# A change to a kernel

A Trainium2 kernel in raw Bass. Each change is traced through the code before it is run; then its result is given, and at the end why.

## The inputs

From the reference program:

~~~python
kernel_name = 'mk_seq_postln_d4_jaxref_r8_19e0b3'
~~~

The reference program's inputs, by name, type and shape:

~~~text
L0_attn_x: float32 [16, 256, 128]
L0_attn_Wq: float32 [6, 128, 128]
L0_attn_bq: float32 [6, 128]
L0_attn_Wk: float32 [6, 128, 128]
L0_attn_bk: float32 [6, 128]
L0_attn_Wv: float32 [6, 128, 128]
L0_attn_bv: float32 [6, 128]
L0_attn_Wo: float32 [6, 128, 128]
L0_attn_bo: float32 [6, 128]
L0_attn_W1: float32 [6, 128, 512]
L0_attn_b1: float32 [6, 512]
L0_attn_W2: float32 [6, 512, 128]
L0_attn_b2: float32 [6, 128]
L0_attn_ln1_g: float32 [6, 128]
L0_attn_ln1_b: float32 [6, 128]
L0_attn_ln2_g: float32 [6, 128]
L0_attn_ln2_b: float32 [6, 128]
L0_attn_lnf_g: float32 [128]
L0_attn_lnf_b: float32 [128]
L0_ffn_shared_w1: float32 [512, 128]
L0_ffn_shared_w2: float32 [128, 512]
L0_ffn_experts_w1: float32 [8, 512, 128]
L0_ffn_experts_w2: float32 [8, 128, 512]
L0_ffn_gate_w: float32 [8, 128]
L1_attn_p20_decay_log: float32 [64]
L1_attn_p20_theta: float32 [64]
L1_attn_ctrl_W: float32 [128, 544]
L1_attn_ctrl_b: float32 [544]
L1_attn_p20c_W: float32 [128, 384]
L1_attn_qconv_w: float32 [128, 4]
L1_attn_kconv_w: float32 [128, 4]
L1_attn_vconv_w: float32 [128, 4]
L1_attn_mnorm_scale: float32 [8]
L1_attn_vnorm_scale: float32 [128]
L1_attn_ramp_logit: float32 [128]
L1_attn_out_W: float32 [256, 128]
L1_attn_out_b: float32 [128]
L1_ffn_w_gate: float32 [352, 128]
L1_ffn_w_up: float32 [352, 128]
L1_ffn_w_down: float32 [128, 352]
L2_attn_Wq: float32 [128, 128]
L2_attn_bq: float32 [128]
L2_attn_Wk: float32 [128, 32]
L2_attn_bk: float32 [32]
L2_attn_Wv: float32 [128, 32]
L2_attn_bv: float32 [32]
L2_attn_Wc: float32 [32, 64]
L2_attn_We: float32 [64, 32]
L2_attn_Wo: float32 [128, 128]
L2_attn_bo: float32 [128]
L2_attn_gamma: float32 [128]
L2_attn_beta: float32 [128]
L2_ffn_w1_w: float32 [512, 128]
L2_ffn_w1_s: float32 [512]
L2_ffn_w2_w: float32 [512, 128]
L2_ffn_w2_s: float32 [512]
L2_ffn_h1_w: float32 [512, 512]
L2_ffn_h1_s: float32 [512]
L2_ffn_h2_w: float32 [512, 512]
L2_ffn_h2_s: float32 [512]
L2_ffn_w3_w: float32 [128, 512]
L2_ffn_w3_s: float32 [128]
L3_attn_Wq: float32 [128, 128]
L3_attn_Wk: float32 [128, 128]
L3_attn_Wv: float32 [128, 128]
L3_attn_Wo: float32 [128, 128]
L3_ffn_w_freq_real: float32 [128, 128]
L3_ffn_w_freq_imag: float32 [128, 128]
L3_ffn_bias: float32 [128]
~~~

## The kernel

This version passes the check below. Parts that the changes do not touch are left out, as marked.

~~~python
from contextlib import ExitStack
import numpy as np
import concourse.bass as bass
from concourse import mybir
ALU = mybir.AluOpType
ACT = mybir.ActivationFunctionType
AX_X = mybir.AxisListType.X
F32 = mybir.dt.float32
BF16 = mybir.dt.bfloat16
U32 = mybir.dt.uint32
P = 128
SEQS, S, D = 16, 256, 128
TOKENS = SEQS * S
GROUP = 512
GROUPS = TOKENS // GROUP
TILES = GROUP // P
ds = bass.ds
# ... lines 18 to 20 left out
def norm_vector(c, dve, nth, rows, rows_ready):
    norm_statistics(c, dve, nth, rows, rows_ready)
    norm_apply(c, dve, nth, rows)
# ... lines 24 to 26 left out
        last = nc_v(c).bn_stats(c.stats[:, t, :], rows[:, t, :])
# ... lines 28 to 31 left out
        last = nc_v(c).bn_aggr(c.meanvar[:, t, :], c.stats[:, t, :])
# ... lines 33 to 38 left out
        last = nc_v(c).tensor_scalar(c.normed[:, t, :], rows[:, t, :], c.meanvar[:, t, 0:1], c.rstd[:, t:t + 1],
                                     ALU.subtract, ALU.mult)
# ... lines 41 to 43 left out
def norm_pool(c, pool, nth):
    pool.wait_ge(c.s_vareps, nth + 1)
    c.nc.gpsimd.tensor_tensor(c.rstd[:], c.vareps[:], c.minus_half[:], ALU.pow).then_inc(c.s_rstd, 1)
def norm_tensor(c, pe, nth):
    pe.wait_ge(c.s_done, nth + 1)
    pe.wait_ge(c.s_normed, nth + 1)
    for t in range(TILES):
        last = c.nc.tensor.transpose(c.turned[:, t * P:(t + 1) * P], c.normed[:, t, :], c.ident[:])
    last.then_inc(c.s_turned, 1)
def norm_scalar(c, act, nth, at, gain=None, bias=None):
    act.wait_ge(c.s_turned, nth + 1)
    if gain is None:
        c.nc.scalar.activation(c.H[:, at], c.turned[:], ACT.Copy).then_inc(c.s_done, 1)
    else:
        c.nc.scalar.activation(c.H[:, at], c.turned[:], ACT.Identity, bias=bias, scale=gain).then_inc(c.s_done, 1)
def fetch_group(c, pool, nth, i):
    pool.wait_ge(c.s_done, nth + 1)
    c.nc.gpsimd.tensor_copy(c.cur[:], c.H[:, ds(i * GROUP, GROUP)]).then_inc(c.s_cur, 1)
# ... lines 62 to 68 left out
def fft_mix(c, base):
    nc = c.nc
    with ExitStack() as ctx:
        def sem(n): return c.sem(n)
        W = load_stage(c, ctx, "s8")
        freq_t = ctx.enter_context(nc.sbuf_tensor("freq_t", [P, 2, P], F32))
        mix = ctx.enter_context(nc.sbuf_tensor("mix", [P, P], F32))
        s_a, s_at, s_m, s_mix, s_rows = sem("fft_a_ready"), sem("fft_at_ready"), sem("fft_m_ready"), sem("fft_mix_ready"), sem("fft_rows_ready")
        bank = c.bank
# ... lines 78 to 101 left out
                    last = nc.tensor.matmul(bank[4][:, t * P:(t + 1) * P], c.ones[0:1, 0:P], W["bias"][0:1], start=False, stop=True)
# ... lines 103 to 105 left out
        def _(dve):
# ... lines 107 to 111 left out
            rows = bank[4][:].rearrange("p (t d) -> p t d", t=TILES)
# ... lines 113 to 119 left out
HEADS, HD, HT = 16, 8, 4
VW = HD + 1
SEQ_G = GROUP // S
# ... lines 123 to 125 left out
class AttentionSems:
    def __init__(self, sem):
        self.s_proj, self.s_qev, self.s_kev = sem("proj_ready"), sem("q_moved"), sem("k_moved")
        self.s_vp, self.s_v = sem("vproj_ready"), sem("v_moved")
        self.s_p1, self.s_mx = sem("scores_ready"), sem("max_taken")
        self.s_negmax, self.s_negpad, self.s_expneg = sem("negmax_ready"), sem("negpad_ready"), sem("expneg_ready")
        self.s_nm, self.s_qaug = sem("negmax_turned"), sem("q_augmented")
        self.s_p2, self.s_e = sem("scores_t_ready"), sem("exp_ready")
        self.s_ot, self.s_o = sem("sums_moved"), sem("sums_turned")
        self.s_pv, self.s_u = sem("pv_ready"), sem("masked_sum_ready")
        self.s_num0, self.s_num, self.s_rec, self.s_att = sem("masked_scaled"), sem("num_ready"), sem("rec_ready"), sem("att_ready")
        self.s_att_t, self.s_att_tm = sem("att_turned"), sem("att_t_moved")
        self.s_rows = sem("rows_ready")
class Attention:
    def __init__(self, c, ctx, tag, causal):
        nc = c.nc
        def sb(n, shape, dt=F32): return ctx.enter_context(nc.sbuf_tensor(tag + n, shape, dt))
        self.c, self.causal = c, causal
        self.q = sb("q", [P, HT, GROUP])
        self.k = sb("k", [P, HT, 4, GROUP])
        self.v = sb("v", [P, TILES, HEADS, 32])
        self.o_t = sb("o_t", [P, HT, S])
        self.mx = sb("mx", [P, JT, HEADS])
        self.negmax = sb("negmax", [P, JT, HEADS])
        self.negpad = sb("negpad", [P, JT, HEADS, 32])
        self.expneg = sb("expneg", [P, JT, HEADS])
        self.e = sb("e", [P, 2, JT, 4, S])
        self.num = sb("num", [P, JT * HEADS, VW])
        self.rec = sb("rec", [P, JT * HEADS])
        self.att = sb("att", [P, TILES, D])
        self.att_t = sb("att_t", [P, GROUP])
        self.sems = c.attention_sems
        b = c.bank
        self.p1 = [b[0], b[1]]
        self.p2 = [c.psum[:, 1024:2048].rearrange("p (t q) -> p t q", t=HT), b[4].rearrange("p (t q) -> p t q", t=HT)]
        self.misc, self.o = b[5], b[6]
        self.both = c.psum[:, 3072:4096]
# ... lines 163 to 169 left out
        c, nc, W = self.c, self.c.nc, self.masks
# ... lines 171 to 196 left out
        c, nc, W = self.c, self.c.nc, self.masks
# ... lines 198 to 318 left out
    def core_scalar(self, act, n):
        nc = self.c.nc
        for s in range(SEQ_G):
# ... lines 322 to 333 left out
            nc.scalar.activation(self.o_t[:].rearrange("p t q -> p (t q)"), self.both, ACT.Copy).then_inc(self.sems.s_ot, 1)
    def rows_tensor(self, pe, n, wo, bias=None):
# ... lines 336 to 343 left out
        last.then_inc(self.sems.s_rows, 1)
    def rows_scalar(self, act, n):
        act.wait_ge(self.sems.s_att_t, n + 1)
        self.c.nc.scalar.activation(self.att_t[:], self.misc, ACT.Copy).then_inc(self.sems.s_att_tm, 1)
def init_attention(c, A, pool, s_init, s_zero):
    c.nc.gpsimd.memset(A.v[:], 0.0).then_inc(s_zero, 1)
    pool.wait_ge(s_zero, 1)
    c.nc.gpsimd.memset(A.v[:].rearrange("p t h v -> p (t h) v")[:, :, 0:1], 1.0)
    c.nc.gpsimd.memset(A.negpad[:], 0.0).then_inc(s_init, 1)
def rope_attention(c, base):
    nc = c.nc
    with ExitStack() as ctx:
        def sem(n): return c.sem("rope_" + n)
        W = load_stage(c, ctx, "s7")
        A = Attention(c, ctx, "rope_", causal=True)
        neg = ctx.enter_context(nc.sbuf_tensor("rope_neg", [P, 2, JT, 2, S], BF16))
        A.masks = {"negq": neg[:, 0], "negk": neg[:, 1], "floor": W["floor"]}
# ... lines 361 to 372 left out
        def _(pool):
            init_attention(c, A, pool, s_init, sem("values_zeroed"))
# ... lines 375 to 378 left out
        def _(pe):
            W.wait(pe)
            pe.wait_ge(s_init, 2)
            with pe.Fori(0, GROUPS) as i:
                pe.wait_ge(c.s_cur, i + (base + 1))
                for w in range(2):
                    for T in range(HT):
                        m = w * HT + T
                        if m >= 1:
                            pe.wait_ge((A.sems.s_qev, A.sems.s_kev)[(m - 1) // HT], (i + n0) * HT + ((m - 1) % HT + 1))
                        wt = W["wqk"].rearrange("p (w x t n) -> p w x t n", w=2, x=2, t=HT)
                        nc.tensor.matmul(A.o, wt[:, w, 0, T], c.cur[:], start=True, stop=True)
                        nc.tensor.matmul(A.misc, wt[:, w, 1, T], c.cur[:], start=True, stop=True).then_inc(A.sems.s_proj, 1)
                pe.wait_ge(A.sems.s_kev, (i + n0) * HT + HT)
                for t in range(TILES):
                    last = nc.tensor.matmul(A.o[:, t * P:(t + 1) * P], c.cur[:, t * P:(t + 1) * P], W["wv"], start=True, stop=True)
                last.then_inc(A.sems.s_vp, 1)
# ... lines 396 to 399 left out
        def _(dve):
# ... lines 401 to 403 left out
            rows = A.o.rearrange("p (t d) -> p t d", t=TILES)
            with dve.Fori(0, GROUPS) as i:
                for w in range(2):
                    for T in range(HT):
                        m = w * HT + T
                        dve.wait_ge(A.sems.s_proj, (i + n0) * (2 * HT) + (m + 1))
                        rot = W["rot"].rearrange("p (w x n) -> p w x n", w=2, x=2)
                        nc.vector.tensor_tensor(t1[:], A.o, rot[:, w, 0], ALU.mult).then_inc(s_straight, 1)
                        nc.vector.tensor_tensor(t2[:], A.misc, rot[:, w, 1], ALU.mult).then_inc(s_swapped, 1)
                        dve.wait_ge(s_straight, i * (2 * HT) + (m + 1))
                        dve.wait_ge(s_swapped, i * (2 * HT) + (m + 1))
                        if w == 0:
                            nc.vector.tensor_tensor(A.q[:, T], t1[:], t2[:], ALU.add).then_inc(A.sems.s_qev, 1)
                        else:
# ... lines 418 to 420 left out
                            for g in range(4):
                                last = nc.vector.tensor_scalar(A.k[:, T, g], t3[:], W["heads"][:, g:g + 1], None, ALU.mult)
                            last.then_inc(A.sems.s_kev, 1)
                        dve.wait_ge((A.sems.s_qev, A.sems.s_kev)[w], (i + n0) * HT + (T + 1))
                dve.wait_ge(A.sems.s_vp, i + (n0 + 1))
                nc.vector.tensor_copy(A.v[:].rearrange("p t h v -> p (t h) v")[:, :, 1:VW],
                                      A.o.rearrange("p (h d) -> p h d", d=HD)).then_inc(A.sems.s_v, 1)
                A.core_vector(dve, i + n0)
                norm_vector(c, dve, i + base, rows, (A.sems.s_rows, i + (n0 + 1)))
        @block.scalar
        def _(act):
            with act.Fori(0, GROUPS) as i:
                A.core_scalar(act, i + n0)
                A.rows_scalar(act, i + n0)
                norm_scalar(c, act, i + base, ds(i * GROUP, GROUP))
    return base + GROUPS
LAYERS = 6
# ... lines 438 to 443 left out
SLOTS = 4
def _bit_rows():
    bits = ((np.arange(S)[None, :] >> np.arange(BITS)[:, None]) & 1).astype(np.float32)
    q = np.tile(bits * -FAR, (1, HEADS))
    k = np.concatenate([np.tile(bits, (1, HEADS)), -np.ones((3, HEADS * S), np.float32)])
# ... lines 449 to 460 stand in the diff
        self.s_turned, self.s_done = sem(tag + "turned_ready"), sem(tag + "group_done")
    def move(self, act, n, bank):
        act.wait_ge(self.s_rows, n + 1)
        self.c.nc.scalar.activation(self.rows[:].rearrange("p t d -> p (t d)"), bank, ACT.Copy).then_inc(self.s_moved, 1)
    def statistics(self, dve, n):
        V = self.c.nc.vector
        dve.wait_ge(self.s_moved, n + 1)
        for t in range(TILES):
            last = V.bn_stats(self.stats[:, t, :], self.rows[:, t, :])
        last.then_inc(self.s_stats, 1)
        dve.wait_ge(self.s_stats, n + 1)
        V.memset(self.c.scratch[:], 0.0)
        for t in range(TILES):
            last = V.bn_aggr(self.meanvar[:, t, :], self.stats[:, t, :])
        last.then_inc(self.s_meanvar, 1)
        dve.wait_ge(self.s_meanvar, n + 1)
        V.tensor_scalar(self.vareps[:], self.meanvar[:, :, 1], 1e-5, None, ALU.add).then_inc(self.s_vareps, 1)
    def root(self, pool, n):
        pool.wait_ge(self.s_vareps, n + 1)
        self.c.nc.gpsimd.tensor_tensor(self.rstd[:], self.vareps[:], self.c.minus_half[:], ALU.pow).then_inc(self.s_rstd, 1)
    def apply(self, dve, n):
        dve.wait_ge(self.s_rstd, n + 1)
        for t in range(TILES):
            last = self.c.nc.vector.tensor_scalar(self.normed[:, t, :], self.rows[:, t, :], self.meanvar[:, t, 0:1],
                                                  self.rstd[:, t:t + 1], ALU.subtract, ALU.mult)
        last.then_inc(self.s_normed, 1)
    def turn(self, pe, n, bank):
        pe.wait_ge(self.s_normed, n + 1)
        for t in range(TILES):
            last = self.c.nc.tensor.transpose(bank[:, t * P:(t + 1) * P], self.normed[:, t, :], self.c.ident)
        last.then_inc(self.s_turned, 1)
    def back(self, act, n, bank, at, gain, bias):
        act.wait_ge(self.s_turned, n + 1)
        self.c.nc.scalar.activation(self.c.H[:, at], bank, ACT.Identity, bias=bias, scale=gain).then_inc(self.s_done, 1)
def encoder(c, base):
    nc = c.nc
    with ExitStack() as ctx:
        own = []
        def sem(n):
            own.append(nc.alloc_semaphore(name="enc_" + n))
            return own[-1]
        def sb(n, shape, dt=F32): return ctx.enter_context(nc.sbuf_tensor("enc_" + n, shape, dt))
        W = load_stage(c, ctx, "s1")
        LQ, LR = load_stage(c, ctx, "layerq0"), load_stage(c, ctx, "layerr0")
        qs, ks = sb("qs", [P, SLOTS, HEADS, S], BF16), sb("ks", [P, SLOTS, HEADS, S], BF16)
# ... lines 506 to 518 left out
        att, att_t = sb("att", [P, TILES, D]), sb("att_t", [P, GROUP])
        held = sb("held", [P, 2, 2, GROUP])
        hidden = sb("hidden", [P, 2, 4, GROUP])
        N1, N2 = Chain(c, sb, sem, "n1_"), Chain(c, sb, sem, "n2_")
# ... lines 523 to 529 left out
        s_fallen, s_u, s_masked = sem("fallen_ready"), sem("masked_sum_ready"), sem("masked_scaled")
        s_p2, s_e, s_pv = sem("scores_t_ready"), sem("exp_ready"), sem("pv_ready")
        s_ot, s_o, s_num, s_rec, s_att = sem("sums_moved"), sem("sums_turned"), sem("num_ready"), sem("rec_ready"), sem("att_ready")
# ... lines 533 to 539 stand in the diff
        p2 = [c.psum[:, 1024:2048].rearrange("p (g q) -> p g q", g=4), bank[4].rearrange("p (g q) -> p g q", g=4)]
# ... lines 541 to 546 stand in the diff
        def at(layer, per, k, nxt=0):
            return layer * per + (nxt * per + k)
        ctx.callback(nc.all_engine_barrier)
        ctx.callback(nc.clear_and_free_semaphores, own)
        def load(eng, layer, nxt, u):
            g, slot = u // SEQ_G, u % SLOTS
            eng.wait_ge(s_stored[g % 2], at(layer, 512, 128 * (g // 2 + 1), nxt))
            for b in range(3):
                rows = slice(3 * HD * b, 3 * HD * (b + 1))
                eng.dma_start(qs[rows, slot].rearrange("p h q -> p (h q)"),
                             c.params["q_pieces"][g, u % 2].rearrange("a (d h) c -> (a d) (h c)", h=HEADS)).then_inc(s_loaded[slot], 16)
                eng.dma_start(ks[rows, slot].rearrange("p h q -> p (h q)"),
# ... lines 559 to 561 left out
        def _(sp):
# ... lines 563 to 565 left out
            for slot in range(SLOTS):
                rows = lambda a: a[:].bitcast(mybir.dt.uint16)[:, slot].rearrange("p h q -> p (h q)")
                sp.dma_start(rows(qs)[PIECES:KEYED], c.params["q_bits"]).then_inc(s_rows_in, 16)
                sp.dma_start(rows(ks)[PIECES:SCORED], c.params["k_bits"]).then_inc(s_rows_in, 16)
# ... lines 570 to 592 left out
            def attend(layer, last):
# ... lines 594 to 598 left out
                if not last:
                    sp.dma_start(LQ.sb[:], c.params["layerq"][1:][ds(layer, 1)].rearrange("l p w -> p (l w)")).then_inc(LQ.sem, 16)
                    first(layer, 1)
                    sp.wait_ge(N2.s_done, at(layer, GROUPS, 2 * GROUPS))
                    sp.dma_start(LR.sb[:], c.params["layerr"][1:][ds(layer, 1)].rearrange("l p w -> p (l w)")).then_inc(LR.sem, 16)
# ... lines 604 to 607 left out
            sp.wait_ge(s_pv, LAYERS * SEQS * HT)
            sp.dma_start(x0, c.x_t).then_inc(s_x0, 16)
        @block.gpsimd
        def _(pool):
            G = nc.gpsimd
            none = no[:].broadcast_to([P, GROUP])
            nought = no[:].unsqueeze(2).broadcast_to([P, JT, HEADS])
            def cut_pieces(layer, nxt, g, w):
# ... lines 616 to 618 left out
                G.tensor_tensor(mid, rest[:, w], none, ALU.add).then_inc(s_mid, 1)
                pool.wait_ge(s_mid, n + 1)
                G.tensor_tensor(low, rest[:, w], mid, ALU.subtract).then_inc(s_low, 1)
            def cut_maxima(layer, nxt, u):
# ... lines 623 to 628 left out
                G.tensor_tensor(piece(0), full(top[:, u % 2]), nought, ALU.add).then_inc(s_cut0, 1)
                pool.wait_ge(s_cut0, n + 1)
                G.tensor_tensor(full(left[:]), full(top[:, u % 2]), piece(0), ALU.subtract).then_inc(s_left0, 1)
                pool.wait_ge(s_left0, n + 1)
                G.tensor_tensor(piece(1), full(left[:]), nought, ALU.add).then_inc(s_cut1, 1)
                pool.wait_ge(s_cut1, n + 1)
                G.tensor_tensor(piece(2), full(left[:]), piece(1), ALU.subtract).then_inc(s_cut2, 1)
            def hold(layer, half, g):
                if half == 0:
                    pool.wait_ge(LR.sem, at(layer, 16, 16))
                    pool.wait_ge(N2.s_done, at(layer, GROUPS, g + 1))
                else:
                    pool.wait_ge(N1.s_done, at(layer, GROUPS, g + 1))
                if g >= 2:
                    pool.wait_ge((N1, N2)[half].s_rows, at(layer, GROUPS, g - 1))
                bias = (LR["bo"], LR["b2"])[half]
                G.tensor_tensor(held[:, half, g % 2], c.H[:, grp(g)], bias.broadcast_to([P, GROUP]), ALU.add).then_inc(s_held[half], 1)
# ... lines 646 to 649 left out
            G.memset(no[:], 0.0)
            G.memset(cut[:], 0.0)
            G.memset(v[:], 0.0).then_inc(s_zero, 1)
            pool.wait_ge(s_zero, 1)
# ... lines 654 to 659 stand in the diff
                    if u + 1 < SEQS:
                        cut_maxima(layer, 0, u + 1)
# ... lines 662 to 667 left out
                    elif m:
                        N1.root(pool, at(layer, GROUPS, m - 1))
                hold(layer, 0, GROUPS - 1)
                hold(layer, 1, 0)
                for g in range(GROUPS):
                    if g:
                        N2.root(pool, at(layer, GROUPS, g - 1))
                    if g == 1:
                        N1.root(pool, at(layer, GROUPS, GROUPS - 1))
                    if g == 3 and not last:
                        first(layer, 1)
                    if g + 1 < GROUPS:
# ... lines 680 to 699 stand in the diff
            def project(layer, nxt, g, w, b):
                pe.wait_ge(LQ.sem, at(layer, 16, 16, nxt))
                pe.wait_ge(N2.s_done, at(layer, GROUPS, g + 1, nxt))
                T_.matmul(b, LQ[("wq", "wk")[w]], c.H[:, grp(g)], start=True, stop=True).then_inc(s_proj, 1)
            def project_v(layer, nxt, g, b):
                for t in range(TILES):
                    a = g * GROUP + t * P
                    last = T_.matmul(b[:, t * P:(t + 1) * P], c.H[:, a:a + P], LQ["wv"], start=True, stop=True)
                last.then_inc(s_vp, 1)
            def fill(layer, nxt, u, f):
# ... lines 710 to 719 left out
                for i in range(2 + 2 * j):
                    h = (2 * f, 4 * (f - 8))[j] + i
                    kw = (S, P)[j]
                    last = T_.matmul(p1[f % 2][:, i * kw:(i + 1) * kw], qs[0:KEYED, slot, h, j * P:(j + 1) * P], ks[0:KEYED, slot, h, 0:kw],
# ... lines 724 to 770 left out
            def att_rows(layer, g, b):
                pe.wait_ge(s_att_tm, at(layer, GROUPS, g + 1))
                pe.wait_ge(s_held[0], at(layer, GROUPS, g + 1))
                for t in range(TILES):
                    sl = slice(t * P, (t + 1) * P)
                    T_.matmul(b[:, sl], att_t[:, sl], LR["wo"], start=True, stop=False)
                    last = T_.matmul(b[:, sl], held[:, 0, g % 2, sl], c.ident, start=False, stop=True)
                last.then_inc(N1.s_rows, 1)
            def up(layer, g):
                pe.wait_ge(N1.s_done, at(layer, GROUPS, g + 1))
                for f in range(4):
# ... lines 782 to 787 left out
                    T_.matmul(up_bank[f], LR["w1"][:, f * P:(f + 1) * P], c.H[:, grp(g)], start=True, stop=True).then_inc(s_h, 1)
            def down(layer, g):
                pe.wait_ge(s_held[1], at(layer, GROUPS, g + 1))
                if g:
                    pe.wait_ge(N2.s_moved, at(layer, GROUPS, g))
                else:
                    pe.wait_ge(s_num, at(layer, 32, 32))
                for t in range(TILES):
                    sl = slice(t * P, (t + 1) * P)
                    T_.matmul(down_bank[:, sl], held[:, 1, g % 2, sl], c.ident, start=True, stop=False)
                    for f in range(4):
                        if t == 0:
# ... lines 800 to 805 stand in the diff
                    m, odd = u // 2, u % 2
                    for T in range(HT):
                        fills = (lambda k: fill(layer, 0, u + 2, 3 * T + k)) if u + 2 < SEQS else (lambda k: None)
# ... lines 809 to 812 left out
                        if T == 0 and not odd and m + 2 < GROUPS:
                            if m >= 2:
                                pe.wait_ge(N1.s_done, at(layer, GROUPS, m - 1))
# ... lines 816 to 821 left out
                        if T == 1 and odd:
                            if m + 1 < GROUPS:
                                pe.wait_ge(s_v, at(layer, GROUPS, m + 2))
                            else:
                                pe.wait_ge(N1.s_moved, at(layer, GROUPS, m))
# ... lines 827 to 841 left out
                        if T == 0 and not odd:
                            if m + 2 < GROUPS:
                                pe.wait_ge(s_rest, at(layer, 2 * GROUPS, 2 * (m + 2) + 1))
                            else:
                                pe.wait_ge(N1.s_done, at(layer, GROUPS, m - 1))
                            masked_sum(layer, u)
                        if T == 0 and odd and m + 1 < GROUPS:
                            if m:
                                pe.wait_ge(N1.s_moved, at(layer, GROUPS, m))
# ... lines 851 to 866 left out
                for g in range(GROUPS):
# ... lines 868 to 873 left out
                    if g == 3 and not last_layer:
                        pe.wait_ge(N1.s_done, at(layer, GROUPS, GROUPS))
# ... lines 876 to 880 left out
                    if g == 5 and not last_layer:
                        for f in range(3, 6):
                            fill(layer, 1, 0, f)
                    if g == 6 and not last_layer:
                        for f in range(9, 12):
                            fill(layer, 1, 0, f)
                    if g == 7 and not last_layer:
                        for f in range(3, 6):
                            fill(layer, 1, 1, f)
                        pe.wait_ge(N2.s_done, at(layer, GROUPS, GROUPS + 6))
                        turn_max(layer, 1, 0)
                    down(layer, g)
                    if g:
                        if g == 1:
                            pe.wait_ge(N1.s_done, at(layer, GROUPS, GROUPS - 1))
                        elif g == 7 and not last_layer:
                            pe.wait_ge(s_nmm, at(layer, SEQS, 1, 1))
                        else:
                            pe.wait_ge(N2.s_done, at(layer, GROUPS, GROUPS + g - 1))
                        N2.turn(pe, at(layer, GROUPS, g - 1), misc)
                    if g == 2:
                        pe.wait_ge(s_att_tm, at(layer, GROUPS, GROUPS))
                        N1.turn(pe, at(layer, GROUPS, GROUPS - 1), bank[0])
                    if g == 3 and not last_layer:
# ... lines 905 to 910 stand in the diff
                            fill(layer, 1, u, f)
                if not last_layer:
                    for f in range(9, 12):
# ... lines 914 to 919 stand in the diff
            for g in range(2):
                for w in range(2):
# ... lines 922 to 928 left out
                    fill(0, 0, u, f)
            turn_max(0, 0, 0)
# ... lines 931 to 943 stand in the diff
            def rest_of(layer, nxt, g, w, b):
                n = at(layer, 2 * GROUPS, 2 * g + w, nxt)
# ... lines 946 to 950 left out
            def move_v(layer, nxt, g, b):
                dve.wait_ge(s_vp, at(layer, GROUPS, g + 1, nxt))
                s = SEQ_G * g % SLOTS
                for i in range(SEQ_G):
                    bias = LQ["bv"].rearrange("p (h d) -> p h d", d=HD).unsqueeze(1).broadcast_to([P, JT, HEADS, HD])
                    last = V.tensor_tensor(v[:, s + i, :, :, 1:VW], b[:, i * S:(i + 1) * S].rearrange("p (c h d) -> p c h d", c=JT, d=HD), bias, ALU.add)
# ... lines 957 to 972 left out
            def normalise(layer, u, half):
# ... lines 974 to 983 left out
                if u % 2 == 0 and u and half == 0:
                    dve.wait_ge(s_att_t, at(layer, GROUPS, u // 2))
# ... lines 986 to 991 stand in the diff
                    for T in range(HT):
                        red = (lambda k: reduce(layer, 0, u + 2, 3 * T + k)) if u + 2 < SEQS else (lambda k: None)
# ... lines 994 to 1004 left out
                        if T == 1 and odd and m:
                            N1.statistics(dve, at(layer, GROUPS, m - 1))
                        if T == 1 and u:
                            normalise(layer, u - 1, 1)
                        if T == 2 and odd and m:
                            N1.apply(dve, at(layer, GROUPS, m - 1))
# ... lines 1011 to 1013 left out
                for g in range(1, GROUPS + 1):
                    n = at(layer, GROUPS, g - 1)
                    go_on = not last
                    if g > 1:
                        dve.wait_ge(N2.s_turned, n)
                    N2.statistics(dve, n)
                    if g == 1:
                        N1.statistics(dve, at(layer, GROUPS, GROUPS - 1))
# ... lines 1022 to 1030 left out
                    N2.apply(dve, n)
                    if g == 1:
                        N1.apply(dve, at(layer, GROUPS, GROUPS - 1))
                    if g == 3 and go_on:
                        for w in range(2):
                            rest_of(layer, 1, 1, w, bank[w])
                    if 4 <= g < GROUPS and go_on:
# ... lines 1038 to 1043 stand in the diff
            dve.wait_ge(s_init, 1)
            for g in range(2):
                for w in range(2):
                    rest_of(0, 0, g, w, bank[w])
            move_v(0, 0, 0, bank[0])
            for u in range(2):
                for f in range(FILLS):
                    reduce(0, 0, u, f)
# ... lines 1052 to 1060 stand in the diff
            def high(layer, nxt, g, w, b):
                act.wait_ge(s_proj, at(layer, 2 * GROUPS, 2 * g + w + 1, nxt))
                if g >= 2:
                    act.wait_ge(s_stored[g % 2], at(layer, 512, 128 * (g // 2), nxt))
                A.activation(pieces[:, g % 2, w, 0], b, ACT.Identity, bias=LQ[("bq", "bk")[w]]).then_inc(s_high, 1)
            def move_max(layer, nxt, u):
                act.wait_ge(s_nm, at(layer, SEQS, u + 1, nxt))
                A.activation(turned_max[:], misc[0:3 * HEADS, 0:S], ACT.Copy).then_inc(s_nmm, 1)
            def fall(layer, nxt, u):
                act.wait_ge(s_top, at(layer, SEQS, u + 1, nxt))
                A.activation(fallen[:, u % 2], top[:, u % 2], ACT.Exp, scale=-HD ** -0.5).then_inc(s_fallen, 1)
            def expo(layer, u, T):
                if 4 * u + T >= 2:
                    act.wait_ge(s_pv, at(layer, SEQS * HT, 4 * u + T - 1))
                for ch in range(JT):
                    act.wait_ge(s_p2, at(layer, 128, 8 * u + 2 * T + ch + 1))
                    A.activation(e_of(T, ch), p2[ch], ACT.Exp, scale=HD ** -0.5).then_inc(s_e, 1)
            def move_sums(layer, u, half):
                act.wait_ge(s_pv, at(layer, SEQS * HT, 4 * u + 2 * half + 2))
                A.activation(o_t[:, 2 * half:2 * half + 2].rearrange("p t q -> p (t q)"), bank[6 + half], ACT.Copy).then_inc(s_ot, 1)
            def move_att(layer, g, b):
                act.wait_ge(s_att_t, at(layer, GROUPS, g + 1))
                A.activation(att_t[:], b, ACT.Copy).then_inc(s_att_tm, 1)
            def gelu(layer, g):
                if g >= 2:
                    act.wait_ge(N2.s_rows, at(layer, GROUPS, g - 1))
                for f in range(4):
                    act.wait_ge(s_h, at(layer, 4 * GROUPS, 4 * g + f + 1))
                    A.activation(hidden[:, g % 2, f], up_bank[f], ACT.Gelu, bias=LR["b1"][:, f:f + 1]).then_inc(s_g, 1)
            def back1(layer, g, b):
# ... lines 1091 to 1096 stand in the diff
                    m, odd = u // 2, u % 2
                    for T in range(HT):
# ... lines 1099 to 1103 left out
                        if T == 0 and odd and m:
                            N1.move(act, at(layer, GROUPS, m - 1), misc)
# ... lines 1106 to 1120 left out
                for g in range(GROUPS):
# ... lines 1122 to 1125 left out
                    if g == 1:
                        N1.move(act, at(layer, GROUPS, GROUPS - 1), bank[1])
# ... lines 1128 to 1133 left out
                    if g:
                        act.wait_ge(N2.s_normed, at(layer, GROUPS, g))
                    N2.move(act, at(layer, GROUPS, g), down_bank)
                    if g:
                        back2(layer, g - 1)
                    if g == 2:
                        back1(layer, GROUPS - 1, bank[0])
# ... lines 1141 to 1147 stand in the diff
                for w in range(2):
                    high(0, 0, g, w, bank[w])
            fall(0, 0, 0)
            move_max(0, 0, 0)
# ... lines 1152 to 1162 stand in the diff
def experts(c, base):
    nc = c.nc
    with ExitStack() as ctx:
        def sem(n): return c.sem("moe_" + n)
        def sb(n, shape, dt=F32): return ctx.enter_context(nc.sbuf_tensor("moe_" + n, shape, dt))
        W = load_stage(c, ctx, "s2")
# ... lines 1169 to 1178 left out
        acc = sb("acc", [P, TILES, D])
# ... lines 1180 to 1194 left out
        def _(pe):
            W.wait(pe)
            with pe.Fori(0, GROUPS) as i:
                pe.wait_ge(c.s_cur, i + (base + 1))
# ... lines 1199 to 1201 left out
                def up(e):
                    for f in range(FC):
# ... lines 1204 to 1207 left out
                        nc.tensor.matmul(c.bank[1 + f], W["w1"][:, at:at + P], c.cur[:], start=True, stop=True).then_inc(s_h, 1)
# ... lines 1209 to 1286 left out
class Quantiser:
    def __init__(self, c, ctx, tag, blocks):
        nc = c.nc
        def sb(n, shape, dt=F32): return ctx.enter_context(nc.sbuf_tensor(tag + n, shape, dt))
        self.nc, self.blocks = nc, blocks
        self.xn, self.low, self.high = sb("xn", [P, blocks, BLK]), sb("low", [P, blocks, BLK]), sb("high", [P, blocks, BLK])
        self.scale, self.inv, self.half = sb("scale", [P, blocks]), sb("inv", [P, blocks]), sb("half", [P, blocks])
        self.sem = c.sem(tag + "step")
    def run(self, dve, n, x, out, done):
        nc = self.nc
        B = x.shape[1]
        xn, low, high = self.xn[:, 0:B], self.low[:, 0:B], self.high[:, 0:B]
        scale, inv, half = self.scale[:, 0:B], self.inv[:, 0:B], self.half[:, 0:B]
# ... lines 1300 to 1303 left out
        step(1, nc.vector.tensor_reduce(scale, x, AX_X, ALU.max, apply_absolute_value=True))
# ... lines 1305 to 1319 left out
def fp4_network(c, base):
    nc = c.nc
    with ExitStack() as ctx:
        def sem(n): return c.sem("fp4_" + n)
        def sb(n, shape, dt=F32): return ctx.enter_context(nc.sbuf_tensor("fp4_" + n, shape, dt))
        W = load_stage(c, ctx, "s4")
# ... lines 1326 to 1337 left out
        s_hq, s_ht, s_htm, s_rows = sem("h_rounded"), sem("h_turned"), sem("h_moved"), sem("rows_ready")
        bank = c.bank
# ... lines 1340 to 1349 left out
        def _(pe):
# ... lines 1351 to 1359 left out
            with pe.Fori(0, GROUPS) as i:
                pe.wait_ge(c.s_cur, i + (base + 1))
# ... lines 1362 to 1388 left out
                last.then_inc(s_rows, 1)
                norm_tensor(c, pe, i + base)
        @block.vector
        def _(dve):
# ... lines 1393 to 1395 left out
            rows = bank[6].rearrange("p (t d) -> p t d", t=TILES)
# ... lines 1397 to 1408 left out
        def _(act):
            for m in range(3):
                act.wait_ge(s_wtp, m + 1)
                nc.scalar.activation(wt[:, m * FF4P:(m + 1) * FF4P], bank[1][:, 0:FF4P], ACT.Copy).then_inc(s_wt, 1)
            with act.Fori(0, GROUPS) as i:
                act.wait_ge(s_xt, i + 1)
                nc.scalar.activation(xq[:], bank[1], ACT.Copy).then_inc(s_xtm, 1)
# ... lines 1416 to 1420 left out
                for k in range(3):
                    act.wait_ge(s_ht, i * 3 + (k + 1))
                    nc.scalar.activation(hq[:, k], bank[1], ACT.Copy).then_inc(s_htm, 1)
# ... lines 1424 to 1427 left out
def linear_attention(c, base):
    nc = c.nc
    with ExitStack() as ctx:
        def sem(n): return c.sem("lin_" + n)
        def sb(n, shape, dt=F32): return ctx.enter_context(nc.sbuf_tensor("lin_" + n, shape, dt))
        W = load_stage(c, ctx, "s5")
# ... lines 1434 to 1442 left out
        inner = sb("inner", [P, GROUP])
        both = sb("both", [P, GROUP])
# ... lines 1445 to 1450 left out
        s_rows, s_rows2 = sem("rows_ready"), sem("sum_rows_ready")
        bank = c.bank
# ... lines 1453 to 1548 left out
        def _(dve):
            W.wait(dve)
            rows = bank[6].rearrange("p (t d) -> p t d", t=TILES)
            with dve.Fori(0, GROUPS) as i:
# ... lines 1553 to 1573 left out
                for m in range(U):
# ... lines 1575 to 1579 left out
                    bias = W["bq"][:, m % HT:m % HT + 1] if m >= HT else 0.0
# ... lines 1581 to 1626 left out
def ternary_network(c, base):
    nc = c.nc
    with ExitStack() as ctx:
        def sem(n): return c.sem("ter_" + n)
        def sb(n, shape, dt=F32): return ctx.enter_context(nc.sbuf_tensor("ter_" + n, shape, dt))
        W = load_stage(c, ctx, "s6")
# ... lines 1633 to 1636 left out
        s_p, s_g, s_y, s_sum, s_rows = sem("product_ready"), sem("gelu_ready"), sem("y_ready"), sem("sum_ready"), sem("rows_ready")
        bank = c.bank
# ... lines 1639 to 1680 left out
        def _(dve):
            W.wait(dve)
            rows = bank[1].rearrange("p (t d) -> p t d", t=TILES)
# ... lines 1684 to 1711 left out
        def sem(n): return c.sem("del_" + n)
        def sb(n, shape, dt=F32, ctx=ctx): return ctx.enter_context(nc.sbuf_tensor("del_" + n, shape, dt))
        W = load_stage(c, ctx, "s3")
# ... lines 1715 to 1717 left out
        bank = c.bank
# ... lines 1719 to 1724 left out
def delta_inputs(c, base, W, q_all, k_all, ka_all, dec_all, bv_all, pn_all):
    nc = c.nc
    with ExitStack() as ctx:
        def sem(n): return c.sem("din_" + n)
        def sb(n, shape, dt=F32): return ctx.enter_context(nc.sbuf_tensor("din_" + n, shape, dt))
# ... lines 1730 to 1735 left out
        root, pn = sb("root", [P, GROUP]), sb("pn", [P, GROUP])
# ... lines 1737 to 1743 left out
        s_cur = sem("group_fetched")
        s_moved = sem("normed_kept")
        s_out = sem("group_through")
        s_fill = sem("filled")
        bank = c.bank
# ... lines 1749 to 1751 left out
        both = lambda a: a[:].unsqueeze(1).broadcast_to([P, SEQ_G, S])
# ... lines 1753 to 1919 left out
        def sem(n): return c.sem("rule_" + n)
        def sb(n, shape, dt=F32): return ctx.enter_context(nc.sbuf_tensor("rule_" + n, shape, dt))
# ... lines 1922 to 1929 left out
        bank = c.bank
# ... lines 1931 to 1990 left out
def delta_output(c, base, W, pn_all, o_all):
    nc = c.nc
    with ExitStack() as ctx:
        def sem(n): return c.sem("dout_" + n)
        def sb(n, shape, dt=F32): return ctx.enter_context(nc.sbuf_tensor("dout_" + n, shape, dt))
        o, pn, sq, root, inv, nr = (sb(n, [P, GROUP]) for n in ("o", "pn", "sq", "root", "inv", "nr"))
        gate, y = sb("gate", [P, TILES, D]), sb("y", [P, TILES, D])
        s_o, s_sq, s_sum, s_root, s_inv, s_nr = sem("o_fetched"), sem("squared"), sem("summed"), sem("root_ready"), sem("inv_ready"), sem("normed")
        s_gp, s_gate, s_out, s_y0, s_y = sem("gate_product"), sem("gate_ready"), sem("projected"), sem("gated"), sem("y_ready")
        bank = c.bank
# ... lines 2001 to 2040 left out
        def _(dve):
            rows = lambda b: bank[b].rearrange("p (t d) -> p t d", t=TILES)
# ... lines 2043 to 2053 left out
class load_stage:
    def __init__(self, c, ctx, name):
        self.layout, width = c.layouts[name]
        self.sb = ctx.enter_context(c.nc.sbuf_tensor(f"par_{name}", [P, width], F32))
        self.sem = c.sem(f"par_{name}_loaded")
        self.src = c.params[name]
# ... lines 2060 to 2070 left out
        def sb(n, shape, dt=F32): return ctx.enter_context(nc.sbuf_tensor(n, shape, dt))
        def sem(n): return ctx.enter_context(nc.semaphore(n))
        c.sem, c.attended = sem, 0
        c.attention_sems = AttentionSems(lambda n: sem("att_" + n))
        c.H = sb("H", [P, TOKENS])
        c.cur = sb("cur", [P, GROUP])
# ... lines 2077 to 2081 left out
        c.normed = sb("normed", [P, TILES, P])
# ... lines 2083 to 2085 left out
        c.psum = ctx.enter_context(nc.psum_tensor("psum", [P, 8 * 512], F32))
        c.bank = [c.psum[:, b * 512:(b + 1) * 512] for b in range(8)]
        c.turned = c.bank[0]
        c.s_cur, c.s_stats, c.s_meanvar, c.s_vareps = sem("group_ready"), sem("stats_ready"), sem("meanvar_ready"), sem("vareps_ready")
        c.s_rstd, c.s_normed, c.s_turned, c.s_done = sem("rstd_ready"), sem("normed_ready"), sem("turned_ready"), sem("group_done")
        C = load_stage(c, ctx, "const")
        c.C = C
        c.ident = C["ident"]
# ... lines 2094 to 2110 left out
        base = 0
# ... lines 2112 to 2145 left out
        add = np.where(seen, 0.0, neg)
# ... lines 2147 to 2266 left out
~~~

## The check

Each version is built for the chip and then run in the instruction-level simulator with its race detector on. The run must end, and the outputs must be finite and agree with the reference within bounds. A version can fail by a data race, a semaphore race, a deadlock, NaN or inf, wrong values, a read of memory that it has not written, or a refusal by the build. The simulator fills memory that was never written with NaN and refuses most reads of bytes that still belong to an earlier tile.

## Change 1, to the kernel above

~~~diff
--- before.py
+++ after.py
@@ -449,12 +449,12 @@
     short = lambda a: (np.ascontiguousarray(a, np.float32).view(np.uint32) >> 16).astype(np.uint16)
     return {"q_bits": short(q), "k_bits": short(k)}
 class Chain:
-    def __init__(self, c, sb, sem, tag):
+    def __init__(self, c, sb, sem, tag, rows=None, normed=None):
         self.c = c
-        self.rows = sb(tag + "rows", [P, TILES, D])
+        self.rows = sb(tag + "rows", [P, TILES, D]) if rows is None else rows
         self.stats, self.meanvar = sb(tag + "stats", [P, TILES, 6]), sb(tag + "meanvar", [P, TILES, 2])
         self.vareps, self.rstd = sb(tag + "vareps", [P, TILES]), sb(tag + "rstd", [P, TILES])
-        self.normed = sb(tag + "normed", [P, TILES, D])
+        self.normed = sb(tag + "normed", [P, TILES, D]) if normed is None else normed
         self.s_rows, self.s_moved = sem(tag + "rows_ready"), sem(tag + "rows_moved")
         self.s_stats, self.s_meanvar, self.s_vareps = sem(tag + "stats_ready"), sem(tag + "meanvar_ready"), sem(tag + "vareps_ready")
         self.s_rstd, self.s_normed = sem(tag + "rstd_ready"), sem(tag + "normed_ready")
@@ -533,7 +533,7 @@
         s_att_t, s_att_tm = sem("att_turned"), sem("att_t_moved")
         s_held = [sem("held1"), sem("held2")]
         s_h, s_g = sem("hidden_ready"), sem("gelu_ready")
-        s_x0, s_rows3 = sem("x0_loaded"), sem("last_rows_ready")
+        s_x0, s_inner, s_sum = sem("x0_loaded"), sem("inner_ready"), sem("sum_ready")
         bank = c.bank
         misc = bank[5]
         p1 = [bank[0], bank[1]]
@@ -541,6 +541,11 @@
         o = [bank[6].rearrange("p (t q) -> p t q", t=2), bank[7].rearrange("p (t q) -> p t q", t=2)]
         up_bank, down_bank = [bank[2], bank[3], bank[4], bank[6]], bank[7]
         x0 = ks[:].rearrange("p a h q -> p (a h q)")[:, 0:2 * TOKENS].bitcast(F32)
+        spare = lambda i: qs[:].rearrange("p a h q -> p (a h q)")[:, 2 * i * GROUP:2 * (i + 1) * GROUP].bitcast(F32)
+        tiled = lambda a: a.rearrange("p (t d) -> p t d", t=TILES)
+        N3 = Chain(c, sb, sem, "n3_", tiled(spare(0)), tiled(spare(1)))
+        N4 = Chain(c, sb, sem, "n4_", tiled(spare(2)), tiled(spare(3)))
+        inner, both = spare(4), spare(5)
         grp = lambda g: slice(g * GROUP, (g + 1) * GROUP)
         zero = W["zero"].rearrange("p (c q) -> p c q", c=JT)
         e_of = lambda T, ch: (e[:, T % 2, 0:HT * S].rearrange("p (g q) -> p g q", g=4), e[:, T % 2, HT * S:].rearrange("p (g q) -> p g q", g=4))[ch]
@@ -654,6 +659,19 @@
             G.memset(v[:].rearrange("p s c h v -> p (s c h) v")[:, :, 0:1], 1.0).then_inc(s_init, 1)
             first(0, 0)
             cut_maxima(0, 0, 0)
+            def close(k):
+                if 0 <= k - 2 < GROUPS:
+                    N3.root(pool, k - 2)
+                if 0 <= k - 4 < GROUPS:
+                    N4.root(pool, k - 4)
+                if 0 <= k - 3 < GROUPS:
+                    g = k - 3
+                    if g == 0:
+                        pool.wait_ge(s_x0, 16)
+                    else:
+                        pool.wait_ge(N4.s_rows, g)
+                    pool.wait_ge(s_inner, g + 1)
+                    G.tensor_tensor(both, inner, x0[:, grp(g)], ALU.add).then_inc(s_sum, 1)
             def attend(layer, last):
                 for u in range(SEQS):
                     m = u // 2
@@ -680,20 +698,15 @@
                         hold(layer, 1, g + 1)
                     if g == 6 and not last:
                         cut_maxima(layer, 1, 0)
+                    if last:
+                        close(g)
                 N2.root(pool, at(layer, GROUPS, GROUPS - 1))
+                if last:
+                    for k in range(GROUPS, GROUPS + 4):
+                        close(k)
             for layer in range(LAYERS - 1):
                 attend(layer, False)
             attend(LAYERS - 1, True)
-            pool.wait_ge(N2.s_done, GROUPS * (LAYERS + 1))
-            with pool.Fori(0, GROUPS) as i:
-                fetch_group(c, pool, i + base, i)
-                norm_pool(c, pool, i + base)
-            pool.wait_ge(s_x0, 16)
-            with pool.Fori(0, GROUPS) as i:
-                n = i + (base + GROUPS)
-                pool.wait_ge(c.s_done, n + 1)
-                G.tensor_tensor(c.cur[:], c.H[:, ds(i * GROUP, GROUP)], x0[:, ds(i * GROUP, GROUP)], ALU.add).then_inc(c.s_cur, 1)
-                norm_pool(c, pool, n)
         @block.tensor
         def _(pe):
             T_ = nc.tensor
@@ -800,6 +813,33 @@
                             pe.wait_ge(s_g, at(layer, 4 * GROUPS, 4 * g + f + 1))
                         last = T_.matmul(down_bank[:, sl], hidden[:, g % 2, f, sl], LR["w2"][:, f * P:(f + 1) * P], start=False, stop=(f == 3))
                 last.then_inc(N2.s_rows, 1)
+            def rows_of(chain, src, b):
+                for t in range(TILES):
+                    last = T_.transpose(b[:, t * P:(t + 1) * P], src[:, t * P:(t + 1) * P], c.ident)
+                last.then_inc(chain.s_rows, 1)
+            def close(k):
+                if 0 <= k - 2 < GROUPS:
+                    g = k - 2
+                    pe.wait_ge(N2.s_done, GROUPS * LAYERS + g + 1)
+                    if g == 0:
+                        pe.wait_ge(N1.s_done, GROUPS * LAYERS)
+                    if g >= 3:
+                        pe.wait_ge(N4.s_moved, g - 2)
+                    rows_of(N3, c.H[:, grp(g)], bank[0])
+                if 0 <= k - 3 < GROUPS:
+                    g = k - 3
+                    if g >= 3:
+                        pe.wait_ge(N4.s_done, g - 2)
+                    N3.turn(pe, g, bank[1])
+                if 0 <= k - 4 < GROUPS:
+                    g = k - 4
+                    pe.wait_ge(s_sum, g + 1)
+                    pe.wait_ge(N3.s_moved, min(g + 3, GROUPS))
+                    rows_of(N4, both, bank[0])
+                if 0 <= k - 5 < GROUPS:
+                    g = k - 5
+                    pe.wait_ge(s_inner, min(g + 3, GROUPS))
+                    N4.turn(pe, g, bank[1])
             def attend(layer, last_layer):
                 pe.wait_ge(LR.sem, at(layer, 16, 16))
                 for u in range(SEQS):
@@ -905,6 +945,8 @@
                         for w in range(2):
                             pe.wait_ge(s_rest, at(layer, 2 * GROUPS, 1 + w, 1))
                             project(layer, 1, 1, w, bank[w])
+                    if last_layer:
+                        close(g)
                     if 4 <= g and not last_layer:
                         u, f0 = ((0, 0), (0, 6), (1, 0), (1, 6))[g - 4]
                         for f in range(f0, f0 + 3):
@@ -914,6 +956,9 @@
                         fill(layer, 1, 1, f)
                 pe.wait_ge(N2.s_done, at(layer, GROUPS, 2 * GROUPS - 1))
                 N2.turn(pe, at(layer, GROUPS, GROUPS - 1), misc)
+                if last_layer:
+                    for k in range(GROUPS, GROUPS + 5):
+                        close(k)
             W.wait(pe)
             pe.wait_ge(s_init, 1)
             pe.wait_ge(s_rows_in, 32 * SLOTS)
@@ -931,13 +976,6 @@
             for layer in range(LAYERS - 1):
                 attend(layer, False)
             attend(LAYERS - 1, True)
-            with pe.Fori(0, 2 * GROUPS) as i:
-                n = i + base
-                pe.wait_ge(c.s_cur, n + 1)
-                for t in range(TILES):
-                    last = T_.transpose(bank[6][:, t * P:(t + 1) * P], c.cur[:, t * P:(t + 1) * P], c.ident)
-                last.then_inc(s_rows3, 1)
-                norm_tensor(c, pe, n)
         @block.vector
         def _(dve):
             V = nc.vector
@@ -986,6 +1024,19 @@
                 t0 = JT * (u % 2)
                 out = att[:, t0:t0 + JT, half * (D // 2):(half + 1) * (D // 2)].rearrange("p j (h d) -> p j h d", d=HD)
                 V.tensor_tensor(out, num[:, half, :, :, 1:VW], rec[:, half].unsqueeze(3).broadcast_to([P, JT, hh, HD]), ALU.mult).then_inc(s_att, 1)
+            def close(k):
+                if 0 <= k - 2 < GROUPS:
+                    N3.statistics(dve, k - 2)
+                if 0 <= k - 4 < GROUPS:
+                    N4.statistics(dve, k - 4)
+                if 0 <= k - 2 < GROUPS:
+                    if k - 2:
+                        dve.wait_ge(N3.s_turned, k - 2)
+                    N3.apply(dve, k - 2)
+                if 0 <= k - 4 < GROUPS:
+                    if k - 4:
+                        dve.wait_ge(N4.s_turned, k - 4)
+                    N4.apply(dve, k - 4)
             def attend(layer, last):
                 for u in range(SEQS):
                     m, odd = u // 2, u % 2
@@ -1038,6 +1089,11 @@
                         u, f0 = ((0, 0), (0, 6), (1, 0), (1, 6))[g - 4]
                         for f in range(f0, f0 + 3):
                             reduce(layer, 1, u, f)
+                    if last:
+                        close(g)
+                if last:
+                    for k in range(GROUPS + 1, GROUPS + 4):
+                        close(k)
             W.wait(dve)
             h = c.H[:].rearrange("p (g s) -> p g s", s=S)
             V.tensor_tensor(h, h, W["pos"].unsqueeze(1).broadcast_to([P, SEQS, S]), ALU.add).then_inc(N2.s_done, GROUPS)
@@ -1052,9 +1108,6 @@
             for layer in range(LAYERS - 1):
                 attend(layer, False)
             attend(LAYERS - 1, True)
-            rows = bank[6].rearrange("p (t d) -> p t d", t=TILES)
-            with dve.Fori(0, 2 * GROUPS) as i:
-                norm_vector(c, dve, i + base, rows, (s_rows3, i + 1))
         @block.scalar
         def _(act):
             A = nc.scalar
@@ -1091,6 +1144,25 @@
                 N1.back(act, at(layer, GROUPS, g), b, grp(g), LR["g1"], LR["be1"])
             def back2(layer, g):
                 N2.back(act, at(layer, GROUPS, g), misc, grp(g), LR["g2"], LR["be2"])
+            def close(k):
+                if 0 <= k - 2 < GROUPS:
+                    if k - 2:
+                        act.wait_ge(N3.s_normed, k - 2)
+                    N3.move(act, k - 2, bank[0])
+                if 0 <= k - 3 < GROUPS:
+                    g = k - 3
+                    act.wait_ge(N3.s_turned, g + 1)
+                    if g:
+                        act.wait_ge(s_sum, g)
+                    A.activation(inner, bank[1], ACT.Identity, bias=W["bf"], scale=W["gf"]).then_inc(s_inner, 1)
+                if 0 <= k - 4 < GROUPS:
+                    if k - 4:
+                        act.wait_ge(N4.s_normed, k - 4)
+                    N4.move(act, k - 4, bank[0])
+                if 0 <= k - 5 < GROUPS:
+                    g = k - 5
+                    act.wait_ge(N4.s_turned, g + 1)
+                    A.activation(c.H[:, grp(g)], bank[1], ACT.Copy).then_inc(N4.s_done, 1)
             def attend(layer, last):
                 act.wait_ge(LR.sem, at(layer, 16, 16))
                 for u in range(SEQS):
@@ -1141,7 +1213,12 @@
                     if g == 3 and not last:
                         for w in range(2):
                             high(layer, 1, 1, w, bank[w])
+                    if last:
+                        close(g)
                 back2(layer, GROUPS - 1)
+                if last:
+                    for k in range(GROUPS, GROUPS + 5):
+                        close(k)
             W.wait(act)
             act.wait_ge(LQ.sem, 16)
             for g in range(2):
@@ -1152,11 +1229,7 @@
             for layer in range(LAYERS - 1):
                 attend(layer, False)
             attend(LAYERS - 1, True)
-            with act.Fori(0, GROUPS) as i:
-                norm_scalar(c, act, i + base, ds(i * GROUP, GROUP), W["gf"], W["bf"])
-            with act.Fori(0, GROUPS) as i:
-                norm_scalar(c, act, i + (base + GROUPS), ds(i * GROUP, GROUP))
-    return base + 2 * GROUPS
+    return base
 EXPERTS = 8
 FF = 4 * D
 FC = FF // P
~~~

### Trace

1. Hunks in order.
   - `Chain.__init__` takes optional `rows` and `normed`.
   - `s_rows3` is replaced by `s_inner` and `s_sum`.
   - `spare(i)` views `qs` as F32. N3 and N4 use spare 0 to 3, `inner` and `both` spare 4 and 5.
   - Pool gains `close(k)` (N3/N4 roots and the sum `inner + x0`), called in the last layer, and loses its two Fori loops.
   - PE gains `rows_of` and `close` (banks 0 and 1, k up to 12) and loses its Fori loop.
   - DVE gains `close` (k up to 11) and loses `norm_vector`.
   - ACT gains `close` (k up to 12) and loses both `norm_scalar` loops.
   - The function returns `base`, no longer `base + 2 * GROUPS`.

2. Shapes. `qs` has 4·16·256 = 16384 BF16 per partition. `spare(i)` takes 1024 of them, i.e. 512 F32, and `spare(5)` ends at 6144, inside the tensor. `tiled` gives [P, 4, 128], the shape the class used before. `x0` lies in `ks`, so the two do not overlap. Pool's new sum has SBUF operands only.

3. Does a fill still read `qs` when `N3.move(0)` writes `spare(0)`? The move waits `N3.s_rows` >= 1, set by PE's first `rows_of(N3, ...)`, which follows every last-layer fill in PE order. Matmuls complete in program order according to the Trainium skill's TensorE page, so the fills are over. `N3.normed`, `inner` and the N4 buffers are written later along the same chain.

4. First use of banks 0 and 1. PE's `close(2)` waits `N1.s_done >= GROUPS * LAYERS` (48), so `back1(GROUPS - 1, bank[0])` has read bank 0, and the earlier `N1.move(..., bank[1])` has finished. The group loop otherwise uses banks 2, 3, 4, 6, 7 and misc = 5. The start is covered.

5. Per trip k, PE does A = N3 rows(k-2) to bank 0, B = `N3.turn`(k-3) to bank 1, C = N4 rows(k-4) to bank 0, D = `N4.turn`(k-5) to bank 1. ACT does `N3.move`(k-2), inner(k-3), `N4.move`(k-4) and the `c.H` write(k-5), in that order.

6. Bank 0, middle trip k = 6. A(4) waits `N4.s_moved` >= 2, so `N4.move`(1) is done. C(2) waits `N3.s_moved` >= 5, so `N3.move`(4) is done. Both reuses are guarded.

7. Bank 0, tail. At k = 10 there is no A, so what orders C(6) after `N4.move`(5)? B(7) at k = 10 waits `N3.s_normed` >= 8. DVE's `close(9)` runs `N4.statistics(5)`, which waits `N4.s_moved` >= 6, before `N3.apply(7)`. At k = 11, C(7) waits `s_sum` >= 8. Pool's `close(10)` issues that sum after `N4.root(6)`, whose `s_vareps` >= 7 follows `N4.s_moved` >= 7. Bank 0 is ordered to its end through these indirect chains.

8. Bank 1, middle trip k = 6. B(3) waits `N4.s_done, g - 2` = 1, so the `c.H` write(0) has read bank 1. D(1) waits `s_inner` >= 4, so inner(3) has read it. At k = 10, B(7) waits `N4.s_done` >= 5, covering `c.H` write(4), and D(5) waits `s_inner` >= 8. All trips up to k = 10 hold.

9. Bank 1 at k = 11. B would be group 8, so its branch and its `N4.s_done` wait are absent. Does anything order D(6) after the `c.H` write(5), `A.activation(c.H[:, grp(g)], bank[1], ACT.Copy)`?
   - D(6) waits `s_inner, min(6 + 3, 8)` = 8. Inner(7) precedes `c.H` write(5) in ACT's `close(10)`, so it proves nothing about it.
   - `N4.turn` waits `N4.s_normed` >= 7, from `N4.apply(6)` in DVE's `close(10)`. That waits `N4.s_turned` >= 6 (D(5) on PE), `N4.s_rstd` >= 7, and earlier `N4.s_moved` >= 7. `N4.move`(6) also stands before `c.H` write(5) on ACT.
   - C(7), just before on PE, waits `s_sum` >= 8 and `N3.s_moved` >= 8. The sum waited on `N4.s_rows` >= 7, `s_inner` >= 8 and vareps 7. None follows `c.H` write(5).
   - PE's last wait on `N4.s_done` is the 5 at k = 10, while `c.H` write(5) raises it to 6.
   
   So PE may write bank 1 with D(6) while ACT still reads group 5 from it. Both hang off D(5)'s `s_turned` = 6 independently: ACT directly, PE through `N4.apply(6)`.

10. At k = 12 the pattern repeats. D(7) waits `N4.s_normed` >= 8, which follows `N4.s_moved` >= 8. `N4.move`(7) precedes `c.H` write(6) in ACT's `close(11)`, so that read of bank 1 is also unordered with D(7). The PSUM page of the Trainium skill calls two engines on the same bank and quadrant a collision that the hardware does not arbitrate.

11. SBUF reuse. `N3.move` waits `N3.s_normed` k-2 before overwriting rows, and DVE waits `s_turned` before `apply` overwrites normed. Inner(g) waits `s_sum` >= g. `both` waits `N4.s_rows` >= g before its rewrite, and `x0` is guarded by `s_x0` >= 16. The `c.H` write(g) follows N3 rows(g) on PE through the chain.

12. Is there a cycle of waits? At trip k, ACT's inner(k-3) needs B(k-3), which needs `N3.apply` from DVE's `close(k-1)` and `N4.s_done` from ACT's `close(k-1)`. C(k-4) needs the sum from Pool's `close(k-1)`. D(k-5) needs `N4.apply` from DVE's `close(k-1)`, and inner(k-3), which stands before any ACT wait on D. DVE's `N4.statistics(k-4)` needs `N4.move` of trip k, reached after C(k-4). Pool's roots need DVE's trip k, whose first vareps precedes its wait on rstd. No cycle appears, and the trip counts (Pool to 11, PE and ACT to 12, DVE to 11) cover all eight groups.

13. Removed blocks. Their `c.s_done`, `c.s_cur` and `c.s_rows`-style counts are no longer raised by this stage, and `return base` matches that. How the next stage orders its read of `c.H` after the encoder lies in omitted lines.

14. Weighing. Values, shapes and progress look sound. The drain trips 11 and 12 lack an order between ACT's bank 1 read and PE's next `N4.turn`, on every schedule as far as ordering goes. The forecast is that the race detector reports bank 1 in the last layer's tail.

Verdict before the run: it fails with a data race (chance of passing: 6 in 100).

### Result

The version failed with a data race.

~~~text
PsumBankConflict: PSUM bank conflict (core 0): PE WRITE(psum) and the earlier Activation READ(psum) both use PSUM bank 1, partitions 0-31, and nothing orders them: the earlier instruction is Activation instruction #2177 and engine PE is only synchronized with Activation instructions through #2176.
Prior Instruction I-31709 : ACT Activation wait:S[enc_n4_turned_ready]>=6 out=[dt.float32@H_set+2560:[[4096, 128], [1, 512]]] in=[dt.float32@psum_set+512:[[4096, 128], [1, 512]], 0, 1, 0] func=ActivationFunctionType.Copy  update:S[enc_n4_group_done]++1
Current Instruction I-20517 :  PE Matmult wait:S[enc_n4_normed_ready]>=7 out=[dt.float32@psum_set+512:[[4096, 128], [1, 128]]] in=[dt.float32@par_const_set:[[128, 128], [1, 128]], dt.float32@enc_qs_set+1536:[[8192, 128], [1, 128]]] start_tensor_calc=True stop_tensor_calc=True is_transpose=True tile_size=(128, 128) tile_position=(0, 0) 
~~~

## Trying a fix

Step 9 found this fault: Activation #2177, waiting `enc_n4_turned_ready` >= 6, reads bank 1 for group 5, while D(6), waiting `enc_n4_normed_ready` >= 7, writes it. Step 10 names its twin, D(7). Each `N4.turn` must itself wait for the previous group's `N4.s_done`.

~~~diff
--- before.py
+++ after.py
@@ -840,4 +840,6 @@
                     g = k - 5
                     pe.wait_ge(s_inner, min(g + 3, GROUPS))
+                    if g:
+                        pe.wait_ge(N4.s_done, g)
                     N4.turn(pe, g, bank[1])
             def attend(layer, last_layer):
~~~

D(6) now waits for `N4.s_done` 6 and D(7) for 7, raised by the reads of groups 5 and 6. For smaller g, `N3.turn` of g + 2 asks the same count or the new wait comes first. The awaited activation needs only D(g - 1), so no cycle arises. The remaining risk is at the stage's end: nothing waits for `N4.s_done` 8, and the next stage relies on the barrier, which was not reached before. Chance of passing: 84 in 100.

The patched version passed the check.

The run confirms the tail's order, a cure; the patched version was not run on a chip. "Each `N4.turn` must itself wait" overstates: turns 1 to 5 had that count from `N3.turn`, always earlier in the same trip, so "or the new wait comes first" is false. "Needs only D(g - 1)" omits C(g), for which `N4.move`(g) waits earlier on ACT.

## Why change 1 failed

The deciding rule is from the Trainium skill's PSUM page: a TensorE write and a ScalarE read on one bank and quadrant collide unarbitrated, with wrong data and `PSUM_COLLISION`. A chip is exposed whenever the two overlap.

Before the change, `norm_tensor` made PE wait `c.s_done, nth + 1` before each group's transposes into `c.turned`, and `norm_scalar` raised `c.s_done` after its read. Every group had its own wait, the last one included. That this count covers the previous group's read supposes a first increment of one, which no printed line shows.

The trace in hindsight. Step 9 decided it: it named the exact pair and set the count 5 that PE had waited for against the 6 that it needed. Step 10 carried this to D(7), which the message does not name; the patched version closes it with `N4.s_done` >= 7.

Step 13 is false in "`c.s_rows`-style counts": no `c.s_rows` is printed. The removed loops raised `c.s_cur`, `c.s_done` and the shared norm semaphores, while `s_rows3` was local. It also left the next-stage order wholly to omitted lines, though the kernel prints `ctx.callback(nc.all_engine_barrier)` for the encoder's exit.

Step 8's "All trips up to k = 10 hold" tested only k = 6 and 10. B(1) does hold: Pool's sum(0) waits `s_inner` >= 1 before `N2.root`(3), which gates `N2.turn`(3) ahead of `close(4)`.

Step 7 recounts correctly, and bank 0 needed no new wait for the run to pass.

To carry over. When a software pipeline's drain trips drop an early stage, check whether that stage's branch carried the wait that protected a PSUM bank or another buffer shared with a later stage. Recount, for each drain trip, the last consumer that the remaining waits actually cover.
